# A change to a kernel

A Trainium2 kernel in Tile. Each change is traced through the code before it is run; then its result is given, and at the end why.

## The inputs

From the reference program:

~~~python
kernel_name = 'mk_adaln_ffn_d1_seqx_r2_eb3615'
_drawn_inputs = setup_inputs
def setup_inputs(seed: int=0):
    np.random.seed(seed)
    _w = jnp.asarray
    def _rec_inputs():
        import jax
        import jax.numpy as jnp
        _rk = jax.random.key(seed)
        x = -0.0003929 + 0.9999 * jax.random.normal(jax.random.fold_in(_rk, 1), (4, 1024, 512), jnp.float32)
        _lenS = 1024 - jax.random.randint(jax.random.fold_in(_rk, 7), (4,), 0, max(1, 1024 // 4) + 1, jnp.int32)
        _lenS2 = 1024 - jax.random.randint(jax.random.fold_in(_rk, 8), (4,), 0, max(1, 1024 // 4) + 1, jnp.int32)
        itok_B_0_63 = jax.random.randint(jax.random.fold_in(_rk, 11), (4,), 0, 64, jnp.int32)
        return (x, itok_B_0_63)
    x, itok_B_0_63 = _rec_inputs()
    def _L0_cond_setup():
        import jax, jax.numpy as jnp
        import numpy as np
        NUM_CATEGORIES = 64
        INPUT_DIM = 512
        HIDDEN_DIM = 512
        B = 128
        S = 64
        key = jax.random.key(seed)
        kx, kc, kw = jax.random.split(key, 3)
        x = jax.random.normal(kx, (B, S, INPUT_DIM), dtype=jnp.float32)
        cat_ids = jax.random.randint(kc, (B,), 0, NUM_CATEGORIES, dtype=jnp.int32)
        W = 0.02 * jax.random.normal(kw, (NUM_CATEGORIES, INPUT_DIM, HIDDEN_DIM), dtype=jnp.float32)
        b = jnp.zeros((NUM_CATEGORIES, HIDDEN_DIM), dtype=jnp.float32)
        return {'x': x, 'cat_ids': cat_ids, 'W': W, 'b': b}
    _L0_cond_all = _L0_cond_setup()
    _L0_cond_in = {k: v for k, v in _L0_cond_all.items() if k in ('W', 'b')}
    del _L0_cond_all
    def _L0_ffn_setup():
        import math
        import jax, jax.numpy as jnp
        import numpy as np
        B, S, D, F, E = (8, 1024, 512, 2048, 8)
        CAPACITY_FACTOR = 1.0
        key = jax.random.key(seed)
        k1, k2, k3, k4 = jax.random.split(key, 4)
        x = jax.random.normal(k1, (B, S, D), dtype=jnp.float32)
        Wr = jax.random.normal(k2, (D, E), dtype=jnp.float32) * (1.0 / math.sqrt(D))
        W1 = jax.random.normal(k3, (E, D, F), dtype=jnp.float32) * (1.0 / math.sqrt(D))
        W2 = jax.random.normal(k4, (E, F, D), dtype=jnp.float32) * (1.0 / math.sqrt(F))
        return {'x': x, 'Wr': Wr, 'W1': W1, 'W2': W2}
    _L0_ffn_all = _L0_ffn_setup()
    _L0_ffn_in = {k: v for k, v in _L0_ffn_all.items() if k in ('Wr', 'W1', 'W2')}
    del _L0_ffn_all
    return {'x': x, 'itok_B_0_63': itok_B_0_63, 'L0_cond_W': _L0_cond_in['W'], 'L0_cond_b': _L0_cond_in['b'], 'L0_ffn_Wr': _L0_ffn_in['Wr'], 'L0_ffn_W1': _L0_ffn_in['W1'], 'L0_ffn_W2': _L0_ffn_in['W2']}
def setup_inputs(seed=0):
    import zlib
    import numpy as np
    out = dict(_drawn_inputs(seed))
    spreads = {'L0_cond_b': (0.0, 0.1)}
    factors = {}
    for name, (base, spread) in spreads.items():
        noise = np.random.default_rng([zlib.crc32(name.encode()), seed]).standard_normal(out[name].shape)
        drawn = base * np.exp(spread * noise) if base else spread * noise
        out[name] = jnp.asarray(drawn.astype(out[name].dtype))
    for name, factor in factors.items():
        out[name] = (out[name] * factor).astype(out[name].dtype)
    return out
~~~

## The kernel

This version passes the check below.

~~~python
from contextlib import ExitStack
import concourse.bass as bass
import concourse.tile as tile
from concourse import mybir
from concourse.masks import make_identity, make_upper_triangular
from concourse._compat import with_exitstack
F32 = mybir.dt.float32
I32 = mybir.dt.int32
AF = mybir.ActivationFunctionType
ALU = mybir.AluOpType
AX = mybir.AxisListType
PSUM = bass.MemoryType.PSUM
DRAM = bass.MemoryType.DRAM
P = 128
FAR = 8192.0
@with_exitstack
def kernel_body(
    ctx: ExitStack,
    tc: tile.TileContext,
    x: bass.AP,
    cat: bass.AP,
    cond_w: bass.AP,
    cond_b: bass.AP,
    wr: bass.AP,
    w1: bass.AP,
    w2: bass.AP,
    out: bass.AP,
):
    nc = tc.nc
    B, S, D = x.shape
    NCAT = cond_w.shape[0]
    E, _, F = w1.shape
    T = B * S
    CAP = -(-T // E)
    KC = D // P
    NT = T // P
    GT = S // P
    XT = 4
    CT = XT * P
    HT = CT // 2
    SC = CAP // P
    HK = KC // 2
    HC = SC // 2
    HD = D // 2
    HB = 2
    NG = F // (2 * HB * P)
    W1G = 3
    NS = E * SC
    Q = 32
    ROW = 2
    xf = x.rearrange("b s d -> (b s) d")
    of = out.rearrange("b s d -> (b s) d")
    const = ctx.enter_context(tc.tile_pool(name="const", bufs=1))
    dram = ctx.enter_context(tc.tile_pool(name="dram", bufs=1, space=DRAM))
    w1p = ctx.enter_context(tc.tile_pool(name="w1p", bufs=W1G))
    xg = ctx.enter_context(tc.tile_pool(name="xg", bufs=SC))
    def keep_warm(pool, n):
        ps = pool.tile([P, D], F32, tag="t", name="ps_idle")
        for _ in range(n):
            nc.tensor.matmul(ps, lhsT=idle[:, 0:P], rhs=idle, start=True, stop=True)
    latest = [None]
    def behind(f, *at):
        with tc.issue_after(latest[0].ins):
            f(*at)
    def unordered(group, ins):
        tc.declare_no_dep(ins.ins, group=group, reason="distinct rows")
        tc.add_to_no_dep_group(group, ins.ins)
    cat_sb = const.tile([1, B], I32, name="cat_sb")
    nc.sync.dma_start(out=cat_sb, in_=cat.unsqueeze(0))
    ident = const.tile([P, P], F32, name="ident")
    make_identity(nc, ident)
    idle = const.tile([P, D], F32, name="idle")
    nc.vector.memset(idle, 0.0)
    wr_sb = const.tile([P, KC, Q], F32, name="wr_sb")
    nc.vector.memset(wr_sb, 0.0)
    nc.scalar.dma_start(
        out=wr_sb[:, :, 0:E], in_=wr.rearrange("(kc p) e -> p kc e", p=P)
    )
    zeros = const.tile([P, T * ROW // P], F32, name="zeros")
    nc.vector.memset(zeros, 0.0)
    slots = dram.tile([T, ROW], F32, name="slots")
    nc.scalar.dma_start(out=slots.rearrange("(p s) r -> p (s r)", p=P), in_=zeros)
    before = const.tile([P, P], F32, name="before")
    make_upper_triangular(nc, before, diag=False)
    ones = const.tile([P, P], F32, name="ones")
    nc.gpsimd.memset(ones, 1.0)
    def counted(name, shape, pattern, base=0, per_partition=0):
        whole = const.tile(shape, I32, name=f"{name}_i")
        nc.gpsimd.iota(whole, pattern=pattern, base=base, channel_multiplier=per_partition)
        real = const.tile(shape, F32, name=name)
        nc.vector.tensor_copy(real, whole)
        return real
    near = counted("near", [P, NT], [[P, NT]], base=-int(FAR), per_partition=1)
    first = counted("first", [P, E], [[-1, E]], base=E)
    carry = const.tile([P, E], F32, name="carry")
    nc.vector.memset(carry, 0.0)
    wrc = [const.tile([P, KC, Q], F32, name=f"wrc_{b}") for b in range(B)]
    for t in wrc:
        nc.vector.memset(t, 0.0)
    xc_dram = dram.tile([T, D], F32, name="xc_dram")
    table = const.tile([P, E, SC, ROW], F32, name="table")
    src_row = const.tile([P, NS], I32, name="src_row")
    dst_row = const.tile([P, NS], I32, name="dst_row")
    BANK = {1: "x", 2: "z", 3: "y", 4: "x", 5: "y", 6: "x", 7: "x"}
    OPENS = (1, 2, 5)
    LAST = {"x": 4, "y": 3, "z": 2}
    banks = {}
    def bank(pool, key, k, shape, name, bufs):
        tag = BANK[k]
        if k in OPENS:
            at = "_".join(str(n) for n in key)
            banks[key, tag] = pool.tile(shape, F32, tag=tag, bufs=bufs, name=f"{name}{tag}_{at}")
        return banks[key, tag]
    def sums(eng, a11, a12, a21, a22, s1, s2, s4):
        eng.tensor_tensor(s1, a21, a22, ALU.add)
        eng.tensor_tensor(a21, a11, a21, ALU.subtract)
        eng.tensor_tensor(s2, s1, a11, ALU.subtract)
        eng.tensor_tensor(s4, a12, s2, ALU.subtract)
    def differences(eng, b11, b12, b21, b22, t1, t2, t4):
        eng.tensor_tensor(t1, b12, b11, ALU.subtract)
        eng.tensor_tensor(b12, b22, b12, ALU.subtract)
        eng.tensor_tensor(t2, b22, t1, ALU.subtract)
        eng.tensor_tensor(t4, b21, t2, ALU.subtract)
    w1s, w2s = {}, {}
    def load_w1(e, g):
        t = w1p.tile([P, 7, HK, HB * P], F32, tag="w1", name=f"w1_{e}_{g}")
        for half in range(2):
            f = half * F // 2 + g * HB * P
            nc.sync.dma_start(
                out=t[:, 2 * half : 2 * half + 2, :, :].rearrange("p a k f -> p (a k) f"),
                in_=w1[e, :, f : f + HB * P].rearrange("(k p) f -> p k f", p=P),
            )
        w1s[e, g] = t
    def sum_w1(e, g):
        sums(nc.vector, *(w1s[e, g][:, k, :, :] for k in range(7)))
    with (
        tc.tile_pool(name="xin", bufs=3) as xin,
        tc.tile_pool(name="cw", bufs=2) as cwp,
        tc.tile_pool(name="wt", bufs=1) as wtp,
        tc.tile_pool(name="xt", bufs=4) as xtp,
        tc.tile_pool(name="xs", bufs=2) as xsp,
        tc.tile_pool(name="rt", bufs=2) as rt,
        tc.tile_pool(name="parts", bufs=1) as parts,
        tc.tile_pool(name="xco", bufs=1) as xco,
        tc.tile_pool(name="ps_l", bufs=1, space=PSUM) as ps_l,
        tc.tile_pool(name="ps_t", bufs=2, space=PSUM) as ps_t,
        tc.tile_pool(name="ps_x", bufs=1, space=PSUM) as ps_x,
    ):
        cond, xrows, xT, xS, wT, logits, routed = {}, {}, {}, {}, {}, {}, {}
        def load_batch(b):
            n = nc.sync.value_load(cat_sb[0:1, b : b + 1], min_val=0, max_val=NCAT - 1)
            w = cwp.tile([P, KC, D], F32, tag="cw", bufs=3, name=f"cw_{b}")
            nc.sync.dma_start(
                out=w,
                in_=cond_w[bass.ds(n, 1), :, :].rearrange("o (kc p) h -> p (o kc) h", p=P),
            )
            bias = cwp.tile([P, D], F32, tag="cb", bufs=3, name=f"cb_{b}")
            nc.sync.dma_start(
                out=bias, in_=cond_b[bass.ds(n, 1), :].to_broadcast([P, D])
            )
            bias_t = cwp.tile([P, KC], F32, tag="cbt", bufs=3, name=f"cbt_{b}")
            nc.sync.dma_start(
                out=bias_t, in_=cond_b[bass.ds(n, 1), :].rearrange("o (kc p) -> p (o kc)", p=P)
            )
            b11, b12, b21, b22 = (
                w[:, i * HK : (i + 1) * HK, j * HD : (j + 1) * HD]
                for i in range(2)
                for j in range(2)
            )
            wd = cwp.tile([P, 4, HK, HD], F32, tag="wd", name=f"wd_{b}")
            t1, t2, t3, t4 = (wd[:, k, :, :] for k in range(4))
            later_sums[b] = (b11, b12, b21, b22, t1, t2, t3, t4)
            cond[b] = (w, bias, bias_t, {1: b11, 2: b21, 3: b22, 4: t4, 5: t1, 6: t2, 7: t3})
        later_sums = {}
        def sum_w(b):
            b11, b12, b21, b22, t1, t2, t3, t4 = later_sums.pop(b)
            nc.vector.tensor_tensor(t1, b12, b11, ALU.subtract)
            nc.vector.tensor_tensor(t2, b22, t1, ALU.subtract)
            nc.vector.tensor_tensor(t3, b22, b12, ALU.subtract)
            nc.vector.tensor_tensor(t4, b21, t2, ALU.subtract)
        def load_x(c):
            t = xin.tile([P, XT, D], F32, tag="x", name=f"x_{c}")
            nc.sync.dma_start(
                out=t,
                in_=xf[c * CT : (c + 1) * CT, :].rearrange("(j p) d -> p j d", p=P),
            )
            xrows[c] = t
        def transpose_x(b, i):
            c, j = b * 2 + i // XT, i % XT
            if j == 0:
                xT[c] = xtp.tile([P, KC, CT], F32, tag="xT", name=f"xT_{c}")
            ps = ps_t.tile([P, KC, P], F32, tag="t", name=f"ps_xT_{c}_{j}")
            for kc in range(KC):
                nc.tensor.transpose(ps[:, kc, :], xrows[c][:, j, kc * P : (kc + 1) * P], ident)
            nc.scalar.copy(xT[c][:, :, j * P : (j + 1) * P], ps)
            if j == XT - 1:
                a11, a12, a21, a22 = (
                    xT[c][:, k * HK : (k + 1) * HK, half * HT : (half + 1) * HT]
                    for half in range(2)
                    for k in range(2)
                )
                t = xsp.tile([P, 4, HK, HT], F32, tag="xs", name=f"xs_{c}")
                s1, s2, s3, s4 = (t[:, k, :, :] for k in range(4))
                nc.vector.tensor_tensor(s1, a21, a22, ALU.add)
                nc.vector.tensor_tensor(s2, s1, a11, ALU.subtract)
                nc.vector.tensor_tensor(s3, a11, a21, ALU.subtract)
                nc.vector.tensor_tensor(s4, a12, s2, ALU.subtract)
                xS[c] = {1: a11, 2: a12, 3: s4, 4: a22, 5: s1, 6: s2, 7: s3}
        def transpose_w(b, hc):
            if hc == 0:
                wT[b] = wtp.tile([P, KC, D], F32, tag="wT", name=f"wT_{b}")
            ps = ps_t.tile([P, KC, P], F32, tag="t", name=f"ps_wT_{b}_{hc}")
            for kc in range(KC):
                nc.tensor.transpose(
                    ps[:, kc, :], cond[b][0][:, kc, hc * P : (hc + 1) * P], ident
                )
            nc.scalar.copy(wT[b][:, hc, :].rearrange("p (k n) -> p k n", n=P), ps)
        sums_of = {}
        def through(b):
            ps = ps_l.tile([P, D], F32, tag="m", name=f"ps_wr_{b}")
            for hc in range(KC):
                nc.tensor.matmul(
                    ps[hc * Q : (hc + 1) * Q, :],
                    lhsT=wr_sb[:, hc, :],
                    rhs=wT[b][:, hc, :],
                    start=True,
                    stop=True,
                )
            part = parts.tile([P, D], F32, tag="part", bufs=2, name=f"part_w_{b}")
            nc.scalar.copy(part, ps)
            ps = ps_l.tile([P, 1], F32, tag="n", name=f"ps_off_{b}")
            for hc in range(KC):
                nc.tensor.matmul(
                    ps[hc * Q : (hc + 1) * Q, :],
                    lhsT=wr_sb[:, hc, :],
                    rhs=cond[b][2][:, hc : hc + 1],
                    start=True,
                    stop=True,
                )
            off = rt.tile([P, 1], F32, tag="off", name=f"off_{b}")
            nc.vector.tensor_copy(off, ps)
            sums_of[b] = (part, off)
        def summed(into, part, name):
            n = D // P
            ps = ps_l.tile([P, n, P], F32, tag="n", name=name)
            for j in range(n):
                nc.tensor.transpose(ps[:, j, :], part[:, j * P : (j + 1) * P], ident)
            nc.vector.tensor_reduce(
                into, ps.rearrange("p j (g q) -> p j q g", q=Q)[:, :, 0:E, :], AX.X, ALU.add
            )
        def through_summed(b):
            summed(wrc[b][:, :, 0:E], sums_of[b][0], f"ps_wrT_{b}")
        def router(b, half):
            c = b * 2 + half
            ps = ps_l.tile([P, CT], F32, tag="m", name=f"ps_lT_{c}")
            for kc in range(KC):
                nc.tensor.matmul(
                    ps[kc * Q : (kc + 1) * Q, :],
                    lhsT=wrc[b][:, kc, :],
                    rhs=xT[c][:, kc, :],
                    start=True,
                    stop=True,
                )
            part = parts.tile([P, CT], F32, tag="part", bufs=2, name=f"part_{c}")
            nc.scalar.activation(part, ps, AF.Identity, bias=sums_of[b][1])
            logits[c] = part
        def router_summed(b, half):
            if half == 0:
                logits[b, "all"] = rt.tile([P, GT, E], F32, tag="lg", name=f"lg_{b}")
            lg = logits[b, "all"]
            c = b * 2 + half
            summed(lg[:, half * XT : (half + 1) * XT, :], logits.pop(c), f"ps_l_{c}")
        def over_experts(ap):
            return ap.unsqueeze(2).to_broadcast([P, GT, E])
        def choose(b):
            lg = logits.pop((b, "all"))
            top = rt.tile([P, GT], F32, tag="top", name=f"top_{b}")
            nc.vector.tensor_reduce(top, lg, AX.X, ALU.max)
            won = rt.tile([P, GT, E], F32, tag="won", name=f"won_{b}")
            nc.vector.tensor_tensor(won, lg, over_experts(top), ALU.is_equal)
            nc.vector.tensor_tensor(
                won, won, first.unsqueeze(1).to_broadcast([P, GT, E]), ALU.mult
            )
            best = rt.tile([P, GT], F32, tag="best", name=f"best_{b}")
            nc.vector.tensor_reduce(best, won, AX.X, ALU.max)
            hot = rt.tile([P, GT, E], F32, tag="hot", name=f"hot_{b}")
            nc.vector.tensor_tensor(hot, won, over_experts(best), ALU.is_equal)
            past = rt.tile([P, GT, E], F32, tag="past", name=f"past_{b}")
            nc.vector.tensor_copy(past[:, 0, :], carry)
            for j in range(1, GT):
                nc.vector.tensor_tensor(
                    past[:, j, :], past[:, j - 1, :], hot[:, j - 1, :], ALU.add
                )
            nc.vector.tensor_tensor(carry, past[:, GT - 1, :], hot[:, GT - 1, :], ALU.add)
            ex = rt.tile([P, GT, E], F32, tag="ex", name=f"ex_{b}")
            nc.vector.tensor_tensor(ex, lg, over_experts(top), ALU.subtract)
            nc.scalar.activation(ex, ex, AF.Exp)
            total = rt.tile([P, GT], F32, tag="total", name=f"total_{b}")
            nc.vector.tensor_reduce(total, ex, AX.X, ALU.add)
            row = rt.tile([P, GT, ROW], F32, tag="row", bufs=B, name=f"row_{b}")
            nc.vector.reciprocal(row[:, :, 0], total)
            nc.vector.tensor_copy(row[:, :, 1], near[:, b * GT : (b + 1) * GT])
            routed[b] = (hot, past, best, row)
        def rank(b):
            hot, past, best, row = routed.pop(b)
            rk = ps_l.tile([P, GT, E], F32, tag="n", name=f"rk_{b}")
            nc.tensor.matmul(rk, lhsT=before, rhs=hot, start=True, stop=False)
            nc.tensor.matmul(rk, lhsT=ones, rhs=past, start=False, stop=True)
            own = rt.tile([P, GT, E], F32, tag="own", name=f"own_{b}")
            nc.vector.tensor_tensor(own, rk, hot, ALU.mult)
            r = rt.tile([P, GT], F32, tag="r", name=f"r_{b}")
            nc.vector.tensor_reduce(r, own, AX.X, ALU.add)
            over = rt.tile([P, GT], F32, tag="over", name=f"over_{b}")
            nc.vector.tensor_scalar(over, r, float(CAP), FAR, ALU.is_ge, ALU.mult)
            at = rt.tile([P, GT], F32, tag="at", name=f"at_{b}")
            nc.vector.scalar_tensor_tensor(at, best, -float(CAP), r, ALU.mult, ALU.add)
            dest = rt.tile([P, GT], I32, tag="dest", bufs=B, name=f"dest_{b}")
            nc.vector.scalar_tensor_tensor(dest, at, float(E * CAP), over, ALU.add, ALU.add)
            for j in range(GT):
                unordered(
                    "slots",
                    nc.gpsimd.indirect_dma_start(
                        out=slots,
                        out_offset=bass.IndirectOffsetOnAxis(ap=dest[:, j : j + 1], axis=0),
                        in_=row[:, j, :],
                        in_offset=None,
                        bounds_check=T - 1,
                        oob_is_err=False,
                    ),
                )
        def linear(b, g, k):
            key = ("lin", b, g)
            c = b * 2 + g
            ps = bank(ps_x, key, k, [P, 2, HD], "xc", bufs=2 if BANK[k] == "x" else 1)
            _, bias, _, right = cond[b]
            for j in range(2):
                for kc in range(HK):
                    nc.tensor.matmul(
                        ps[:, j, :],
                        lhsT=xS[c][k][:, kc, j * P : (j + 1) * P],
                        rhs=right[k][:, kc, :],
                        start=(k in OPENS and j == 0 and kc == 0),
                        stop=(k == LAST[BANK[k]] and j == 1 and kc == HK - 1),
                        skip_group_check=True,
                    )
            def plus_bias(into, half):
                nc.vector.tensor_tensor(
                    into,
                    ps,
                    bias[:, half * HD : (half + 1) * HD].unsqueeze(1).to_broadcast([P, 2, HD]),
                    ALU.add,
                )
            def block(i, j):
                return xco.tile([P, 2, HD], F32, tag=f"c{i}{j}", name=f"xc{i}{j}_{c}")
            def done(t, i, j):
                at = c * CT + i * HT
                nc.sync.dma_start(
                    out=xc_dram[at : at + HT, j * HD : (j + 1) * HD].rearrange(
                        "(j p) d -> p j d", p=P
                    ),
                    in_=t,
                )
            if k in (1, 6, 7):
                banks[key, k] = parts.tile([P, 2, HD], F32, tag=f"s{k}", name=f"s{k}_{b}_{g}")
                plus_bias(banks[key, k], 0 if k == 1 else 1)
            if k in (2, 3):
                t = block(0, int(k == 3))
                latest[0] = nc.vector.tensor_tensor(
                    t, ps, banks.pop((key, 1 if k == 2 else 6)), ALU.add
                )
                done(t, 0, int(k == 3))
            if k == 7:
                t = block(1, 1)
                nc.vector.tensor_tensor(t, banks[key, "y"], banks.pop((key, 7)), ALU.add)
                done(t, 1, 1)
            if k == 4:
                t = block(1, 0)
                plus_bias(t, 0)
                done(t, 1, 0)
        ORDER = (
            [(0, k) for k in (1, 2, 6, 5, 7)]
            + [(1, 1), (0, 4), (0, 3)]
            + [(1, k) for k in (6, 5, 7, 2, 4, 3)]
        )
        X, WT, WM, WS = transpose_x, transpose_w, through, through_summed
        R, RS = router, router_summed
        beside = {
            (0, 0): [(sum_w, 0), (WM, 0)],
            (0, 1): [(X, 0, 4), (X, 0, 5), (WS, 0)],
            (0, 2): [(X, 0, 6), (X, 0, 7), (R, 0, 0)],
            (0, 3): [(WT, 1, 0)],
            (0, 4): [(WT, 1, 1), (RS, 0, 0)],
            (0, 5): [(WT, 1, 2), (R, 0, 1)],
            (0, 6): [(WT, 1, 3)],
            (0, 7): [(X, 1, 0), (WM, 1), (RS, 0, 1), (choose, 0)],
            (0, 8): [(X, 1, 1), (behind, sum_w, 1)],
            (0, 9): [(X, 1, 2), (WS, 1)],
            (0, 10): [(X, 1, 3)],
            (0, 11): [(X, 1, 4), (R, 1, 0)],
            (0, 12): [(X, 1, 5), (rank, 0)],
            (0, 13): [(X, 1, 6), (X, 1, 7), (RS, 1, 0)],
            (1, 0): [(R, 1, 1), (WT, 2, 0)],
            (1, 1): [(WT, 2, 1)],
            (1, 2): [(RS, 1, 1), (choose, 1), (WT, 2, 2)],
            (1, 3): [(WT, 2, 3)],
            (1, 4): [(X, 2, 0), (WM, 2)],
            (1, 5): [(X, 2, 1), (rank, 1)],
            (1, 6): [(X, 2, 2), (WS, 2)],
            (1, 7): [(X, 2, 3)],
            (1, 8): [(X, 2, 4), (R, 2, 0)],
            (1, 9): [(X, 2, 5), (behind, sum_w, 2)],
            (1, 10): [(X, 2, 6), (RS, 2, 0)],
            (1, 11): [(X, 2, 7)],
            (1, 12): [(R, 2, 1), (WT, 3, 0)],
            (1, 13): [(WT, 3, 1)],
            (2, 0): [(WT, 3, 2), (RS, 2, 1), (choose, 2)],
            (2, 1): [(X, 3, 0), (WT, 3, 3)],
            (2, 2): [(X, 3, 1), (WM, 3)],
            (2, 3): [(X, 3, 2), (rank, 2)],
            (2, 4): [(X, 3, 3), (WS, 3)],
            (2, 5): [(X, 3, 4)],
            (2, 6): [(X, 3, 5), (R, 3, 0)],
            (2, 7): [(X, 3, 6)],
            (2, 8): [(X, 3, 7), (RS, 3, 0)],
            (2, 9): [(behind, sum_w, 3)],
            (2, 10): [(R, 3, 1)],
            (2, 12): [(RS, 3, 1), (choose, 3)],
            (2, 11): [(behind, sum_w1, 0, 0)],
            (3, 2): [(rank, 3)],
            (3, 4): [(behind, sum_w1, 0, 1)],
            (3, 7): [(behind, sum_w1, 0, 2)],
        }
        loads = {
            (0, 0): [(load_x, 3)],
            (0, 2): [(load_x, 4)],
            (0, 11): [(load_x, 5)],
            (1, 0): [(load_batch, 3), (load_x, 6)],
            (1, 5): [(load_w1, 0, 0)],
            (1, 8): [(load_x, 7)],
            (1, 12): [(load_w1, 0, 1)],
            (2, 3): [(load_w1, 0, 2)],
        }
        with tc.manual_schedule(engines={mybir.EngineType.PE, mybir.EngineType.SP}):
            load_x(0)
            load_batch(0)
            load_x(1)
            load_batch(1)
            load_x(2)
            load_batch(2)
            keep_warm(ps_t, 6)
            for i in range(XT):
                transpose_x(0, i)
            for hc in range(KC):
                transpose_w(0, hc)
            for b in range(B):
                for i, (g, k) in enumerate(ORDER):
                    linear(b, g, k)
                    for f, *at in loads.get((b, i), []) + beside.get((b, i), []):
                        f(*at)
            keep_warm(ps_t, 7)
        nc.scalar.dma_start(
            out=table.rearrange("p e c r -> p e (c r)"),
            in_=slots.rearrange("(e p c) r -> p e (c r)", e=E, c=SC),
        )
        token = table.rearrange("p e c r -> p (e c) r")[:, :, 1]
        nc.gpsimd.tensor_scalar(src_row, token, FAR, float(T - 1), ALU.add, ALU.min)
        nc.gpsimd.tensor_scalar(dst_row, token, FAR, None, ALU.add)
    xep = ctx.enter_context(tc.tile_pool(name="xep", bufs=1, reuse_waits="tile"))
    snap = ctx.enter_context(tc.tile_pool(name="snap", bufs=1, reuse_waits="tile"))
    xr = ctx.enter_context(tc.tile_pool(name="xr", bufs=SC, reuse_waits="tile"))
    rowp = ctx.enter_context(tc.tile_pool(name="rowp", bufs=2, reuse_waits="tile"))
    hp = ctx.enter_context(tc.tile_pool(name="hp", bufs=NG, reuse_waits="tile"))
    w2p = ctx.enter_context(tc.tile_pool(name="w2p", bufs=1, reuse_waits="tile"))
    ps_e = ctx.enter_context(tc.tile_pool(name="ps_e", bufs=2, space=PSUM, reuse_waits="tile"))
    ps_p = ctx.enter_context(tc.tile_pool(name="ps_p", bufs=2, space=PSUM, reuse_waits="tile"))
    rows, residual, xes, hs = {}, {}, {}, {}
    def load_w2(e):
        names = ("b11", "b12", "b21", "b22", "t1", "t2", "t4")
        t = {k: w2p.tile([P, NG * HB, D // 2], F32, tag=k, name=f"w2_{k}_{e}") for k in names}
        for k in ("b11", "b21", "b12", "b22"):
            i, j = int(k[1]) - 1, int(k[2]) - 1
            nc.sync.dma_start(
                out=t[k],
                in_=w2[
                    e, i * F // 2 : (i + 1) * F // 2, j * D // 2 : (j + 1) * D // 2
                ].rearrange("(m p) d -> p m d", p=P),
            )
        w2s[e] = t
    def sum_w2(e, part):
        m = slice(part * NG * HB // 2, (part + 1) * NG * HB // 2)
        names = ("b11", "b12", "b21", "b22", "t1", "t2", "t4")
        differences(nc.vector, *(w2s[e][k][:, m, :] for k in names))
    def gather(e, pool, source, into, at):
        for c in range(SC):
            n = e * SC + c
            into[n] = pool.tile([P, D], F32, tag="rows", name=f"rows_{n}")
            nc.gpsimd.indirect_dma_start(
                out=into[n],
                out_offset=None,
                in_=source,
                in_offset=bass.IndirectOffsetOnAxis(ap=at[:, c : c + 1], axis=0),
            )
    def fetch(e):
        at = rowp.tile([P, 2 * SC], I32, tag="at", name=f"at_{e}")
        n = min(2 * SC, NS - e * SC)
        nc.vector.tensor_copy(at[:, 0:n], src_row[:, e * SC : e * SC + n])
        gather(e, xr, xf, residual, at[:, 0:SC])
        if e + 1 < E:
            gather(e + 1, xg, xc_dram, rows, at[:, SC : 2 * SC])
    def transpose_rows(e, c):
        if c == 0:
            xes[e] = xep.tile([P, 7, HK, HC * P], F32, tag="xe", name=f"xe_{e}")
        t = xes[e]
        r = rows.pop(e * SC + c)
        ps = ps_e.tile([P, KC, P], F32, tag="t", name=f"ps_e_{e}_{c}")
        for kc in range(KC):
            nc.tensor.transpose(ps[:, kc, :], r[:, kc * P : (kc + 1) * P], ident)
        half, at = divmod(c, HC)
        nc.vector.tensor_copy(
            t[:, 2 * half : 2 * half + 2, :, at * P : (at + 1) * P].rearrange(
                "p b k n -> p (b k) n"
            ),
            ps,
        )
        if c == SC - 1:
            differences(nc.vector, *(t[:, k, :, :] for k in (0, 2, 1, 3, 4, 5, 6)))
    LEFT = {1: 0, 2: 1, 3: 6, 4: 3, 5: 4, 6: 5, 7: 2}
    RIGHT1 = {1: 0, 2: 1, 3: 3, 4: 6, 5: 4, 6: 5, 7: 2}
    RIGHT2 = {1: "b11", 2: "b21", 3: "b22", 4: "t4", 5: "t1", 6: "t2", 7: "b12"}
    def first_layer(e, g, k):
        key = (1, e, g)
        ps = bank(ps_p, key, k, [P, HB, HC * P], "h", bufs=2)
        for j in range(HB):
            for kc in range(HK):
                nc.tensor.matmul(
                    ps[:, j, :],
                    lhsT=w1s[e, g][:, LEFT[k], kc, j * P : (j + 1) * P],
                    rhs=xes[e][:, RIGHT1[k], kc, :],
                    start=(k in OPENS and j == 0 and kc == 0),
                    stop=(k == LAST[BANK[k]] and j == HB - 1 and kc == HK - 1),
                    skip_group_check=True,
                )
        if k == 1:
            hs[e, g] = hp.tile([P, 7, HB, HC * P], F32, tag="h", name=f"h_{e}_{g}")
        h = hs[e, g]
        if k in (1, 6, 7):
            banks[key, k] = snap.tile([P, HB, HC * P], F32, tag=f"s{k}", name=f"s{k}_{e}_{g}")
            nc.scalar.copy(banks[key, k], ps)
        def total(into, ps, part):
            latest[0] = nc.vector.tensor_tensor(into, ps, part, ALU.add)
            nc.scalar.activation(into, into, AF.Relu)
        if k == 2:
            total(h[:, 0, :, :], ps, banks.pop((key, 1)))
        if k == 7:
            total(h[:, 3, :, :], banks[key, "y"], banks.pop((key, 7)))
        if k == 4:
            nc.scalar.activation(h[:, 1, :, :], ps, AF.Relu)
        if k == 3:
            total(h[:, 2, :, :], ps, banks.pop((key, 6)))
            sums(nc.vector, *(h[:, i, :, :] for i in range(7)))
    def second_layer(e, k):
        key = (2, e)
        ps = bank(ps_p, key, k, [P, HC, HD], "y", bufs=2)
        def add(ps, half, at, part):
            n = e * SC + half * HC + at
            row = residual[n][:, part * HD : (part + 1) * HD]
            nc.vector.scalar_tensor_tensor(
                row, ps[:, at, :], table[:, e, half * HC + at, 0:1], row, ALU.mult, ALU.add
            )
        for at in range(HC):
            for m in range(NG * HB):
                nc.tensor.matmul(
                    ps[:, at, :],
                    lhsT=hs[e, m // HB][:, LEFT[k], m % HB, at * P : (at + 1) * P],
                    rhs=w2s[e][RIGHT2[k]][:, m, :],
                    start=(k in OPENS and at == 0 and m == 0),
                    stop=(k == LAST[BANK[k]] and at == HC - 1 and m == NG * HB - 1),
                    skip_group_check=True,
                )
            if k in (1, 2):
                add(ps, 0, at, 0)
            if k in (6, 3):
                add(ps, 0, at, 1)
            if k == 7:
                add(ps, 1, at, 1)
                add(banks[key, "y"], 1, at, 1)
            if k == 4:
                add(ps, 1, at, 0)
            if k in (3, 4):
                n = e * SC + (k == 4) * HC + at
                unordered(
                    "out",
                    nc.gpsimd.indirect_dma_start(
                        out=of,
                        out_offset=bass.IndirectOffsetOnAxis(ap=dst_row[:, n : n + 1], axis=0),
                        in_=residual.pop(n),
                        in_offset=None,
                        bounds_check=T - 1,
                        oob_is_err=False,
                    )
                )
    with tc.manual_schedule(engines={mybir.EngineType.SP}):
        gather(0, xg, xc_dram, rows, src_row)
        for c in range(SC):
            transpose_rows(0, c)
        for e in range(E):
            for g in range(NG):
                first_layer(e, g, 1)
                first_layer(e, g, 2)
                if g > 0:
                    first_layer(e, g - 1, 4)
                    first_layer(e, g - 1, 3)
                    ahead = e * NG + g - 1 + W1G
                    if ahead < E * NG:
                        load_w1(*divmod(ahead, NG))
                    if ahead > W1G and ahead <= E * NG:
                        behind(sum_w1, *divmod(ahead - 1, NG))
                if g >= 2:
                    behind(sum_w2, e, g - 2)
                if g == 1:
                    behind(fetch, e)
                if e == 0 and g > 0:
                    if g == 1:
                        load_w2(0)
                    q = slice((g - 1) * T // (NG - 1) // P * P, g * T // (NG - 1) // P * P)
                    nc.sync.dma_start(out=of[q, :], in_=xf[q, :])
                first_layer(e, g, 6)
                first_layer(e, g, 5)
                first_layer(e, g, 7)
            second_layer(e, 1)
            first_layer(e, NG - 1, 4)
            first_layer(e, NG - 1, 3)
            if (e + 1) * NG - 1 + W1G < E * NG:
                load_w1(e + 1, W1G - 1)
            if e + 1 < E:
                behind(sum_w1, e + 1, W1G - 2)
            for c, k in enumerate((2, 6, 5, 7)):
                second_layer(e, k)
                if e + 1 < E:
                    transpose_rows(e + 1, c)
            second_layer(e, 3)
            second_layer(e, 4)
            if e + 1 < E:
                load_w2(e + 1)
_INS = ["x", "itok_B_0_63", "L0_cond_W", "L0_cond_b", "L0_ffn_Wr", "L0_ffn_W1", "L0_ffn_W2"]
_OUTS = [((4, 1024, 512), "float32")]
def kernel(**inputs):
    import numpy as _np
    import concourse.bacc as _bacc
    import concourse.tile as _tile
    from concourse import mybir as _mybir
    from concourse.bass_utils import run_bass_kernel_spmd as _run
    nc = _bacc.Bacc("TRN2", target_bir_lowering=False, num_devices=1)
    arrays, args = {}, []
    for name in _INS:
        a = _np.ascontiguousarray(inputs[name])
        arrays[f"in_{name}_dram"] = a
        args.append(
            nc.dram_tensor(
                f"in_{name}_dram", a.shape, _mybir.dt.from_np(a.dtype), kind="ExternalInput"
            ).ap()
        )
    for i, (shape, dtype) in enumerate(_OUTS):
        dt = _mybir.dt.from_np(_np.dtype(dtype))
        args.append(nc.dram_tensor(f"out_{i}_dram", shape, dt, kind="ExternalOutput").ap())
    with _tile.TileContext(nc) as tc:
        kernel_body(tc, *args)
    r = _run(nc, [arrays], core_ids=[0])
    return r.results[0]["out_0_dram"]
~~~

## The check

Each version is built for the chip and then run in the instruction-level simulator with its race detector on. The run must end, and the outputs must be finite and agree with the reference within bounds. A version can fail by a data race, a semaphore race, a deadlock, NaN or inf, wrong values, a read of memory that it has not written, or a refusal by the build. The simulator fills memory that was never written with NaN and refuses most reads of bytes that still belong to an earlier tile. Tile gives a tile its slot at its first write; tiles of one tag take their slots in the order in which the code first writes them, while other ready work may be reordered; a deadlock over slots is found when the kernel is built. The race detector takes semaphore waits and drains, with what follows from them, as order. Queue order serves between TensorE's matmuls and transposes, except in the row-tile case below; on another engine it does not order a compute instruction's write after an earlier compute instruction's read, whatever the distance. It also counts as data races, when nothing orders them, two engines on one PSUM bank and 32-partition quadrant, reads included; two matmuls from different row tiles of one tiling mode into one bank and quadrant; and two Pool instructions in which different Q7 cores both read or both write the same 16 partitions, the cores being counted from each operand's start partition. A wait on an engine's compute instruction covers its earlier compute instructions. Most reads of SBUF or PSUM bytes last written under another tensor's name are refused, padding included.

## Change 1, to the kernel above

~~~diff
--- before.py
+++ after.py
@@ -97,8 +97,8 @@
     wrc = [const.tile([P, KC, Q], F32, name=f"wrc_{b}") for b in range(B)]
     for t in wrc:
         nc.vector.memset(t, 0.0)
-    xc_dram = dram.tile([T, D], F32, name="xc_dram")
-    table = const.tile([P, E, SC, ROW], F32, name="table")
+    xc_dram = [dram.tile([T, HD], F32, name=f"xc{j}_dram") for j in range(2)]
+    table = const.tile([P, SC, E, ROW], F32, name="table")
     src_row = const.tile([P, NS], I32, name="src_row")
     dst_row = const.tile([P, NS], I32, name="dst_row")
     BANK = {1: "x", 2: "z", 3: "y", 4: "x", 5: "y", 6: "x", 7: "x"}
@@ -141,7 +141,6 @@
         tc.tile_pool(name="xs", bufs=2) as xsp,
         tc.tile_pool(name="rt", bufs=2) as rt,
         tc.tile_pool(name="parts", bufs=1) as parts,
-        tc.tile_pool(name="xco", bufs=1) as xco,
         tc.tile_pool(name="ps_l", bufs=1, space=PSUM) as ps_l,
         tc.tile_pool(name="ps_t", bufs=2, space=PSUM) as ps_t,
         tc.tile_pool(name="ps_x", bufs=1, space=PSUM) as ps_x,
@@ -313,9 +312,9 @@
             over = rt.tile([P, GT], F32, tag="over", name=f"over_{b}")
             nc.vector.tensor_scalar(over, r, float(CAP), FAR, ALU.is_ge, ALU.mult)
             at = rt.tile([P, GT], F32, tag="at", name=f"at_{b}")
-            nc.vector.scalar_tensor_tensor(at, best, -float(CAP), r, ALU.mult, ALU.add)
+            nc.vector.scalar_tensor_tensor(at, r, float(E), best, ALU.mult, ALU.subtract)
             dest = rt.tile([P, GT], I32, tag="dest", bufs=B, name=f"dest_{b}")
-            nc.vector.scalar_tensor_tensor(dest, at, float(E * CAP), over, ALU.add, ALU.add)
+            nc.vector.scalar_tensor_tensor(dest, at, float(E), over, ALU.add, ALU.add)
             for j in range(GT):
                 unordered(
                     "slots",
@@ -331,7 +330,7 @@
         def linear(b, g, k):
             key = ("lin", b, g)
             c = b * 2 + g
-            ps = bank(ps_x, key, k, [P, 2, HD], "xc", bufs=2 if BANK[k] == "x" else 1)
+            ps = bank(ps_x, key, k, [P, 2, HD], "xc", bufs=1 if BANK[k] == "z" else 2)
             _, bias, _, right = cond[b]
             for j in range(2):
                 for kc in range(HK):
@@ -350,31 +349,27 @@
                     bias[:, half * HD : (half + 1) * HD].unsqueeze(1).to_broadcast([P, 2, HD]),
                     ALU.add,
                 )
-            def block(i, j):
-                return xco.tile([P, 2, HD], F32, tag=f"c{i}{j}", name=f"xc{i}{j}_{c}")
             def done(t, i, j):
                 at = c * CT + i * HT
                 nc.sync.dma_start(
-                    out=xc_dram[at : at + HT, j * HD : (j + 1) * HD].rearrange(
-                        "(j p) d -> p j d", p=P
-                    ),
+                    out=xc_dram[j][at : at + HT, :].rearrange("(j p) d -> p j d", p=P),
                     in_=t,
                 )
             if k in (1, 6, 7):
-                banks[key, k] = parts.tile([P, 2, HD], F32, tag=f"s{k}", name=f"s{k}_{b}_{g}")
+                banks[key, k] = parts.tile(
+                    [P, 2, HD], F32, tag=f"s{k}", bufs=2, name=f"s{k}_{b}_{g}"
+                )
                 plus_bias(banks[key, k], 0 if k == 1 else 1)
             if k in (2, 3):
-                t = block(0, int(k == 3))
-                latest[0] = nc.vector.tensor_tensor(
-                    t, ps, banks.pop((key, 1 if k == 2 else 6)), ALU.add
-                )
+                t = banks.pop((key, 1 if k == 2 else 6))
+                latest[0] = nc.vector.tensor_tensor(t, ps, t, ALU.add)
                 done(t, 0, int(k == 3))
-            if k == 7:
-                t = block(1, 1)
-                nc.vector.tensor_tensor(t, banks[key, "y"], banks.pop((key, 7)), ALU.add)
+            if k == (7 if b < B - 1 else 5):
+                t = banks.pop((key, 7))
+                nc.vector.tensor_tensor(t, banks[key, "y"], t, ALU.add)
                 done(t, 1, 1)
             if k == 4:
-                t = block(1, 0)
+                t = parts.tile([P, 2, HD], F32, tag="c", bufs=2, name=f"xc10_{c}")
                 plus_bias(t, 0)
                 done(t, 1, 0)
         ORDER = (
@@ -382,6 +377,10 @@
             + [(1, 1), (0, 4), (0, 3)]
             + [(1, k) for k in (6, 5, 7, 2, 4, 3)]
         )
+        ORDERS = [ORDER] * (B - 1) + [
+            [(g, k) for g in range(2) for k in (1, 2, 6, 7, 4)]
+            + [(g, k) for k in (5, 3) for g in range(2)]
+        ]
         X, WT, WM, WS = transpose_x, transpose_w, through, through_summed
         R, RS = router, router_summed
         beside = {
@@ -420,15 +419,14 @@
             (2, 4): [(X, 3, 3), (WS, 3)],
             (2, 5): [(X, 3, 4)],
             (2, 6): [(X, 3, 5), (R, 3, 0)],
-            (2, 7): [(X, 3, 6)],
-            (2, 8): [(X, 3, 7), (RS, 3, 0)],
+            (2, 7): [(X, 3, 6), (X, 3, 7)],
+            (2, 8): [(R, 3, 1), (RS, 3, 0)],
             (2, 9): [(behind, sum_w, 3)],
-            (2, 10): [(R, 3, 1)],
-            (2, 12): [(RS, 3, 1), (choose, 3)],
+            (2, 10): [(RS, 3, 1), (choose, 3)],
             (2, 11): [(behind, sum_w1, 0, 0)],
-            (3, 2): [(rank, 3)],
-            (3, 4): [(behind, sum_w1, 0, 1)],
-            (3, 7): [(behind, sum_w1, 0, 2)],
+            (3, 0): [(rank, 3)],
+            (3, 5): [(behind, sum_w1, 0, 1)],
+            (3, 9): [(behind, sum_w1, 0, 2)],
         }
         loads = {
             (0, 0): [(load_x, 3)],
@@ -453,18 +451,20 @@
             for hc in range(KC):
                 transpose_w(0, hc)
             for b in range(B):
-                for i, (g, k) in enumerate(ORDER):
+                for i, (g, k) in enumerate(ORDERS[b]):
                     linear(b, g, k)
                     for f, *at in loads.get((b, i), []) + beside.get((b, i), []):
                         f(*at)
-            keep_warm(ps_t, 7)
+            keep_warm(ps_t, 2)
         nc.scalar.dma_start(
-            out=table.rearrange("p e c r -> p e (c r)"),
-            in_=slots.rearrange("(e p c) r -> p e (c r)", e=E, c=SC),
+            out=table.rearrange("p c e r -> p (c e r)"),
+            in_=slots.rearrange("(p s) r -> p (s r)", p=P),
         )
-        token = table.rearrange("p e c r -> p (e c) r")[:, :, 1]
-        nc.gpsimd.tensor_scalar(src_row, token, FAR, float(T - 1), ALU.add, ALU.min)
-        nc.gpsimd.tensor_scalar(dst_row, token, FAR, None, ALU.add)
+        token = table[:, :, :, 1].rearrange("p c e -> p e c")
+        for row, *ops in ((src_row, float(T - 1), ALU.add, ALU.min), (dst_row, None, ALU.add)):
+            nc.gpsimd.tensor_scalar(
+                row.rearrange("p (e c) -> p e c", c=SC), token, FAR, *ops
+            )
     xep = ctx.enter_context(tc.tile_pool(name="xep", bufs=1, reuse_waits="tile"))
     snap = ctx.enter_context(tc.tile_pool(name="snap", bufs=1, reuse_waits="tile"))
     xr = ctx.enter_context(tc.tile_pool(name="xr", bufs=SC, reuse_waits="tile"))
@@ -490,40 +490,52 @@
         m = slice(part * NG * HB // 2, (part + 1) * NG * HB // 2)
         names = ("b11", "b12", "b21", "b22", "t1", "t2", "t4")
         differences(nc.vector, *(w2s[e][k][:, m, :] for k in names))
-    def gather(e, pool, source, into, at):
-        for c in range(SC):
-            n = e * SC + c
-            into[n] = pool.tile([P, D], F32, tag="rows", name=f"rows_{n}")
-            nc.gpsimd.indirect_dma_start(
-                out=into[n],
-                out_offset=None,
-                in_=source,
-                in_offset=bass.IndirectOffsetOnAxis(ap=at[:, c : c + 1], axis=0),
-            )
+    def gather(e, pool, sources, into, at):
+        n = D // len(sources)
+        for j, source in enumerate(sources):
+            for c in range(SC):
+                if j == 0:
+                    into[e * SC + c] = pool.tile(
+                        [P, D], F32, tag="rows", name=f"rows_{e * SC + c}"
+                    )
+                nc.gpsimd.indirect_dma_start(
+                    out=into[e * SC + c][:, j * n : (j + 1) * n],
+                    out_offset=None,
+                    in_=source,
+                    in_offset=bass.IndirectOffsetOnAxis(ap=at[:, c : c + 1], axis=0),
+                )
     def fetch(e):
         at = rowp.tile([P, 2 * SC], I32, tag="at", name=f"at_{e}")
         n = min(2 * SC, NS - e * SC)
         nc.vector.tensor_copy(at[:, 0:n], src_row[:, e * SC : e * SC + n])
-        gather(e, xr, xf, residual, at[:, 0:SC])
+        gather(e, xr, [xf], residual, at[:, 0:SC])
         if e + 1 < E:
             gather(e + 1, xg, xc_dram, rows, at[:, SC : 2 * SC])
-    def transpose_rows(e, c):
-        if c == 0:
+    def transpose_rows(e, c, parts=range(2)):
+        if e not in xes:
             xes[e] = xep.tile([P, 7, HK, HC * P], F32, tag="xe", name=f"xe_{e}")
         t = xes[e]
-        r = rows.pop(e * SC + c)
-        ps = ps_e.tile([P, KC, P], F32, tag="t", name=f"ps_e_{e}_{c}")
-        for kc in range(KC):
-            nc.tensor.transpose(ps[:, kc, :], r[:, kc * P : (kc + 1) * P], ident)
+        r = rows[e * SC + c]
         half, at = divmod(c, HC)
+        n = len(parts)
+        lo = parts[0] * HK
+        ps = ps_e.tile([P, KC, P], F32, tag="t", name=f"ps_e_{e}_{c}_{lo}")
+        for kc in range(n * HK):
+            nc.tensor.transpose(ps[:, kc, :], r[:, (lo + kc) * P : (lo + kc + 1) * P], ident)
         nc.vector.tensor_copy(
-            t[:, 2 * half : 2 * half + 2, :, at * P : (at + 1) * P].rearrange(
-                "p b k n -> p (b k) n"
-            ),
-            ps,
+            t[
+                :, 2 * half + parts[0] : 2 * half + parts[0] + n, :, at * P : (at + 1) * P
+            ].rearrange("p b k n -> p (b k) n"),
+            ps[:, 0 : n * HK, :],
         )
         if c == SC - 1:
-            differences(nc.vector, *(t[:, k, :, :] for k in (0, 2, 1, 3, 4, 5, 6)))
+            b11, b21, b12, b22, t1, t2, t4 = (t[:, k, :, :] for k in range(7))
+            if 0 in parts:
+                nc.vector.tensor_tensor(t1, b12, b11, ALU.subtract)
+            if 1 in parts:
+                nc.vector.tensor_tensor(t2, b22, t1, ALU.subtract)
+                nc.vector.tensor_tensor(b12, b22, b12, ALU.subtract)
+                nc.vector.tensor_tensor(t4, b21, t2, ALU.subtract)
     LEFT = {1: 0, 2: 1, 3: 6, 4: 3, 5: 4, 6: 5, 7: 2}
     RIGHT1 = {1: 0, 2: 1, 3: 3, 4: 6, 5: 4, 6: 5, 7: 2}
     RIGHT2 = {1: "b11", 2: "b21", 3: "b22", 4: "t4", 5: "t1", 6: "t2", 7: "b12"}
@@ -565,7 +577,7 @@
             n = e * SC + half * HC + at
             row = residual[n][:, part * HD : (part + 1) * HD]
             nc.vector.scalar_tensor_tensor(
-                row, ps[:, at, :], table[:, e, half * HC + at, 0:1], row, ALU.mult, ALU.add
+                row, ps[:, at, :], table[:, half * HC + at, e, 0:1], row, ALU.mult, ALU.add
             )
         for at in range(HC):
             for m in range(NG * HB):
@@ -599,31 +611,42 @@
                         oob_is_err=False,
                     )
                 )
-    with tc.manual_schedule(engines={mybir.EngineType.SP}):
+    def between(e, g):
+        if g > 0:
+            first_layer(e, g - 1, 4)
+            first_layer(e, g - 1, 3)
+            ahead = e * NG + g - 1 + W1G
+            if ahead < E * NG:
+                load_w1(*divmod(ahead, NG))
+            if ahead > W1G and ahead <= E * NG:
+                behind(sum_w1, *divmod(ahead - 1, NG))
+        if g >= 2:
+            behind(sum_w2, e, g - 2)
+        if g == 1:
+            behind(fetch, e)
+        if e == 0 and g > 0:
+            if g == 1:
+                load_w2(0)
+            q = slice((g - 1) * T // (NG - 1) // P * P, g * T // (NG - 1) // P * P)
+            nc.sync.dma_start(out=of[q, :], in_=xf[q, :])
+    with tc.manual_schedule(engines={mybir.EngineType.PE, mybir.EngineType.SP}):
         gather(0, xg, xc_dram, rows, src_row)
-        for c in range(SC):
-            transpose_rows(0, c)
+        for k, part in ((1, [0]), (5, [0]), (2, [1])):
+            for c in range(SC):
+                transpose_rows(0, c, part)
+                if (k, c) in ((1, HC - 1), (5, SC - 1), (2, HC - 1)):
+                    for g in range(2):
+                        first_layer(0, g, k)
         for e in range(E):
             for g in range(NG):
+                if e == 0 and g < 2:
+                    first_layer(e, g, 6)
+                    first_layer(e, g, 7)
+                    between(e, g)
+                    continue
                 first_layer(e, g, 1)
                 first_layer(e, g, 2)
-                if g > 0:
-                    first_layer(e, g - 1, 4)
-                    first_layer(e, g - 1, 3)
-                    ahead = e * NG + g - 1 + W1G
-                    if ahead < E * NG:
-                        load_w1(*divmod(ahead, NG))
-                    if ahead > W1G and ahead <= E * NG:
-                        behind(sum_w1, *divmod(ahead - 1, NG))
-                if g >= 2:
-                    behind(sum_w2, e, g - 2)
-                if g == 1:
-                    behind(fetch, e)
-                if e == 0 and g > 0:
-                    if g == 1:
-                        load_w2(0)
-                    q = slice((g - 1) * T // (NG - 1) // P * P, g * T // (NG - 1) // P * P)
-                    nc.sync.dma_start(out=of[q, :], in_=xf[q, :])
+                between(e, g)
                 first_layer(e, g, 6)
                 first_layer(e, g, 5)
                 first_layer(e, g, 7)
~~~

### Trace

1. The hunks, in order.
- `xc_dram` becomes two DRAM tiles `[T, HD]`, and `table` becomes `[P, SC, E, ROW]`.
- Pool `xco` goes.
- In `rank`, `at` and `dest` use a rank-major slot number.
- In `linear`, `bank(...)` gets `bufs=1 if BANK[k] == "z" else 2`; `s1`, `s6` and `s7` get two slots; blocks are summed in place; a tag `c` with two slots appears.
- `ORDERS` gives batch 3 its own order, `beside` is retimed, and the second `keep_warm` drops to 2.
- The `table` load and `src_row`/`dst_row` follow the new layout.
- `gather` reads several sources, and `transpose_rows` takes `parts`.
- `between` is factored out, PE joins the manual schedule, and expert 0's first two groups are reordered.

2. Constants: B=4, T=4096, D=512, E=8, F=2048, CAP=512, KC=4, GT=8, CT=512, HT=256, SC=4, HK=2, HC=2, HD=256, HB=2, NG=4, NS=32.

3. DRAM halves. `done` writes `xc_dram[j][at : at + HT, :]` for at = c·512 + i·256. Over c=0..7, i=0..1, j=0..1, that fills 4096 rows of both halves. Batch 3 issues the (1,1) block at k=5 in place of k=7, so each block is still written once. The names `xc0_dram` and `xc1_dram` are distinct, as with the `wrc_{b}` list. Complete.

4. Does the slot number stay right? `first` holds E − e, so `best` = E − e. `at` = 8r − best and `dest` = 8r − (8 − e) + 8 = 8r + e. For r=0, e=0 it is 0; for r=511, e=7 it is 4095. A token with r ≥ 512 gains 8192 and fails `bounds_check=T - 1`. The load `"(p s) r -> p (s r)"` puts row 32p + 8c + e at `table[p, c, e]`, so rank 4p + c. All 512 ranks per expert appear, and `table[:, half * HC + at, e, 0:1]` indexes the same way. `token` as `p e c` against `row.rearrange("p (e c) -> p e c", c=SC)` agrees in shape [128, 8, 4]. The starred unpacking gives `FAR, 4095.0, add, min` and `FAR, None, add`. Values agree.

5. PSUM in the first phase. `ps_l`, `ps_t` and `ps_x` are open together in the one `with`. Each bank is 2 KiB per partition, there are eight, and a PSUM tile is padded to a bank.
- `ps_l`, bufs=1: tag `m` (`[P, D]` and `[P, CT]`, 512 fp32 = 2048 B) and tag `n` (`[P, 4, P]` at most, 2048 B): 2 banks.
- `ps_t`, bufs=2: tag `t`, `[P, KC, P]`, 2048 B: 2 banks.
- `ps_x`, `[P, 2, HD]` = 2048 B: tag `x` opened by k=1, tag `z` by k=2, tag `y` by k=5.

Before, `bufs=2 if BANK[k] == "x" else 1` gave x 2, z 1, y 1, so 4 banks and 8 in all: exactly full. The new expression gives x 2, y 2, z 1, so 5 banks, and 2 + 2 + 5 = 9.

6. Does anything in the diff give a bank back? The context lines still show `tc.tile_pool(name="ps_l", bufs=1, space=PSUM)` and `ps_t` with bufs=2. No tag of `ps_l` is merged: `ps_wr`/`ps_lT` stay on `m`, and `ps_off`, `ps_wrT`, `ps_l`, `rk` stay on `n`. `keep_warm(ps_t, ...)` keeps tag `t`. `BANK` and `OPENS` are unprinted in the diff and so unchanged. The Trainium skill's PSUM page gives 16 KiB per partition, and nine banks need 18 KiB. Nothing closes this.

7. Is the second `y` idle, so that it might not be charged? Batch 3 ends 5(g0), 5(g1), 3(g0), 3(g1), so both `y` banks are live at once, and the slots of a tag are reserved by `bufs`. The request is real: three pools that overlap in lifetime ask for nine banks.

8. SBUF, since `parts` grows. Bytes per partition with 32-byte padding: const 7296; w1p 3·14336 = 43008; xg 8192; xin 24576; cw 24576; cb 6144; cbt 96; wd 16384; wt 8192; xt 32768; xs 16384; rt 64 + 3072 + 384 + 256 + 128 = 3904. These add to 191520. `parts` holds part 4096, s1/s6/s7 12288 and c 4096, which is 20480. The sum is 212000 against about 212992 (208 KiB). It fits by under 1 KiB on this padding.

9. In-place sums: `tensor_tensor(t, ps, t, ALU.add)` reads one PSUM input and one SBUF input and writes the same elements. Legal. For b=3, k=5 comes after 7, so `(key, 7)` exists when popped; the read of `y` precedes k=3's accumulation, and Tile orders that pair through the bank. In batch 3 `x` runs 1, 6, 7, 4 per g; `s6` of both groups waits for k=3, and its two slots hold them.

10. `xT`/`xS` in batch 3: (2,7) makes X 6 and 7 before R(3,1) at (2,8), and RS(3,1) at (2,10) precedes `choose`. Producers come first.

11. Second phase. `ps_e` 2 banks and `ps_p` three tags of two, 6 banks: 8, unchanged. `transpose_rows(0, c, [0])` fills planes 0 and 2 with the first 256 columns; at c=3 it writes `t1` = plane 2 − plane 0, which is `RIGHT1[5]`'s plane 4. k=1 needs plane 0, ready after c=1. k=2 needs plane 1 from part 1 after c=1. k=6 and k=7 come after part 1's c=3, which writes `t2` and the new `b12`. Both groups keep `x` and `y` open; `x`, `y` and `z` have two slots each. Then 4 and 3 for g=0 come in `between(0, 1)`, before g=2 opens. The order holds.

12. Ranking. The ninth PSUM bank is met when the pools of the first phase are laid out, on every schedule and before any simulation; no other fault was found in the changed arithmetic. The forecast is that the build will refuse the kernel for lack of PSUM space, with nine banks asked of eight.

Verdict before the run: the build refuses it (chance of passing: 5 in 100).

### Result

The version was refused by the build.

~~~text
ValueError: Not enough space for pool "ps_x" with 10 kb per partition, max_allocated=0 in MemoryType.PSUM. There was 4 banks left
  Pool allocated at kernel.py:146
  line 690, in kernel: kernel_body(tc, *args)
~~~

## Trying a fix

Step 5 found it: `ps_x` asks 10 kb, which is `x` 2, `y` 2 and `z` 1, while `ps_l` and `ps_t` leave 4 banks. Step 7 shows that `y` needs both. A `z` bank is brief, so it can share their two slots. Step 11 also overlooks `snap`: `s6` has one slot, but group 1's k=7 precedes group 0's k=3, a likely deadlock.

~~~diff
--- before.py
+++ after.py
@@ -106,9 +106,11 @@
     LAST = {"x": 4, "y": 3, "z": 2}
     banks = {}
-    def bank(pool, key, k, shape, name, bufs):
+    def bank(pool, key, k, shape, name, bufs, slot=None):
         tag = BANK[k]
         if k in OPENS:
             at = "_".join(str(n) for n in key)
-            banks[key, tag] = pool.tile(shape, F32, tag=tag, bufs=bufs, name=f"{name}{tag}_{at}")
+            banks[key, tag] = pool.tile(
+                shape, F32, tag=slot or tag, bufs=bufs, name=f"{name}{tag}_{at}"
+            )
         return banks[key, tag]
     def sums(eng, a11, a12, a21, a22, s1, s2, s4):
@@ -331,5 +333,6 @@
             key = ("lin", b, g)
             c = b * 2 + g
-            ps = bank(ps_x, key, k, [P, 2, HD], "xc", bufs=1 if BANK[k] == "z" else 2)
+            slot = "x" if BANK[k] == "x" else "y"
+            ps = bank(ps_x, key, k, [P, 2, HD], "xc", bufs=2, slot=slot)
             _, bias, _, right = cond[b]
             for j in range(2):
@@ -641,7 +644,7 @@
             for g in range(NG):
                 if e == 0 and g < 2:
+                    between(e, g)
                     first_layer(e, g, 6)
                     first_layer(e, g, 7)
-                    between(e, g)
                     continue
                 first_layer(e, g, 1)
~~~

The first phase now asks 2 + 2 + 4 = 8 banks. In batches 0 to 2 at most one `y` and one `z` are live; in batch 3 both `z` end before either `y` opens. Calling `between` first lets group 0's k=3 release `s6` before group 1's k=6 needs it, at no space. Risks: SBUF at 212000 bytes, and another wait cycle now that PE order is manual. A pass is more likely than not. Chance of passing: 79 in 100.

The patched version passed the check.

The run confirms that the patched version fits the eight PSUM banks and builds; it was not run on a chip. All three hunks were tested together, so the `s6` cycle stays unproven. The patch cures the fault for the check and keeps two `y` sums open in batch 3. In the first phase `z` and `y` tiles now wait on shared slots, an overlap given up. A second slot for `s6` would be another place to mend.

## Why change 1 failed

The deciding rule is the PSUM capacity on the Trainium skill's PSUM page: eight banks of 2 KiB per partition. Every slot that `bufs` reserves counts, for all pools open together. Before the change `y` had one slot, and `ORDER` closed group 0's `y` at k=3 before group 1 opened its own, so one slot was enough.

The likely second fault rests on another rule: a tile of a one-slot tag cannot be written before the earlier tile's last use. If a fixed engine order puts that use behind an instruction that needs the new write, the waits close a cycle. The original loop ran group g - 1's k=3 before group g's k=6.

On a chip. The build refuses this version, so no program exists and nothing reaches a chip.

The trace in hindsight. Steps 5 and 6 decided it; the result settles that all five slots of `ps_x` are charged, as step 7 held. Step 6 calls `BANK` unprinted in the diff, but it stands there as an unchanged context line; the conclusion is not affected.

Step 11 misses a wait in "The order holds". For expert 0 the copy of group 1's k=6 waits for the `s6` slot, group 1's k=7 must wait for that copy before it writes the same bank, and group 0's k=3, whose sum frees the slot, stands after that k=7 in the manual PE order. That is likely a deadlock at the build; no run met it alone. The patched version lacks it, since `between(e, g)` comes first.

The byte sum 212000 of step 8 recounts correctly. No step rested on left-out lines.

To carry over. When a change raises `bufs` on a PSUM tag or adds a tag, add up the banks of all PSUM pools open at the same time. When it also reorders a manual PE schedule, check each tag, above all those with one slot, for a write whose slot is freed only behind an instruction that waits for that write.
